# A change to a kernel

A Trainium2 kernel in raw Bass. Each change is traced through the code before it is run; then its result is given, and at the end why.

## The inputs

From the reference program:

~~~python
kernel_name = 'mk_cond_seq_d2_seqx_r4_7568c9'
~~~

The reference program's inputs, by name, type and shape:

~~~text
x: float32 [128, 64, 256]
cond_1024: float32 [128, 256]
L0_cond_mat_qkv_w: float32 [768, 256]
L0_cond_q_bias: float32 [256]
L0_cond_v_bias: float32 [256]
L0_cond_scale_mul: float32 [1, 16, 1, 1]
L0_cond_proj_w: float32 [256, 256]
L0_cond_proj_b: float32 [256]
L0_cond_ada_w: float32 [1536, 256]
L0_cond_ada_b: float32 [1536]
L0_cond_fc1_w: float32 [1024, 256]
L0_cond_fc1_b: float32 [1024]
L0_cond_fc2_w: float32 [256, 1024]
L0_cond_fc2_b: float32 [256]
L1_cond_norm_g: float32 [256]
L1_cond_norm_b: float32 [256]
L1_cond_Wq: float32 [256, 256]
L1_cond_bq: float32 [256]
L1_cond_Wk: float32 [256, 256]
L1_cond_bk: float32 [256]
L1_cond_Wv: float32 [256, 256]
L1_cond_bv: float32 [256]
L1_cond_emb_W: float32 [256, 512]
L1_cond_emb_b: float32 [512]
L1_cond_sn_g: float32 [256]
L1_cond_sn_b: float32 [256]
L1_cond_out_W: float32 [256, 256]
L1_cond_out_b: float32 [256]
~~~

## The kernel

This version passes the check below. Parts that the changes do not touch are left out, as marked.

~~~python
import math
from contextlib import ExitStack
import numpy as np
import concourse.bass as bass
from concourse import mybir
ALU = mybir.AluOpType
ACT = mybir.ActivationFunctionType
F32 = mybir.dt.float32
BF16 = mybir.dt.bfloat16
X_AXIS = mybir.AxisListType.X
P = 128
B, L, C = 128, 64, 256
H = 16
HD = C // H
D_FF = 1024
NC_ = C // P
SEQ = P // L
TILES = B // SEQ
UNROLL = 4
GROUPS = TILES // UNROLL
# ... lines 21 to 26 stand in the diff
LN2 = math.log(2.0)
# ... lines 28 to 31 left out
    def slot(self, slots):
        return self.u % slots
# ... lines 34 to 39 left out
def pipeline(eng, stages, tiles=TILES, unroll=UNROLL, reach=4):
    deepest = max(lag for lag, _ in stages)
    ahead = min(lag for lag, _ in stages)
    first = -(-(deepest + reach) // unroll)
    last = tiles // unroll + ahead // unroll
    def step(j, u, known):
        for lag, stage in stages:
            if known and not 0 <= unroll * j + u - lag < tiles:
                continue
            stage(Tile(j, u - lag, unroll))
    for s in range(unroll * (ahead // unroll), unroll * first):
        step(0, s, True)
    with eng.Fori(first, last) as j:
        for u in range(unroll):
            step(j, u, False)
    for s in range(unroll * last, tiles + deepest):
        step(0, s, True)
# ... lines 57 to 67 left out
class Shared:
    def __init__(self, nc, ctx):
        def sb(name, shape, dt):
            return ctx.enter_context(nc.sbuf_tensor(name, shape, dt))
# ... lines 72 to 75 left out
        self.eps_ln = sb("eps_ln", [P, 1], F32)
# ... lines 77 to 83 stand in the diff
        self.w_qv3 = sb("w_qv3", [P, NC_, 2 * C], F32)
        self.w_k3 = sb("w_k3", [P, NC_, C], F32)
        self.w_out3 = sb("w_out3", [P, NC_, C], F32)
        self.fc1_full = sb("fc1_full", [P, NC_, D_FF], F32)
# ... lines 88 to 98 stand in the diff
        self.b_norm3 = sb("b_norm3", [P, NC_], F32)
# ... lines 100 to 103 left out
def setup(nc, m, x, cond, qkv_w, q_bias, v_bias, scale_mul, proj_w, proj_b, ada_w, ada_b,
          fc1_w, fc1_b, fc2_w, fc2_b, norm_g, norm_b, wq, bq, wk, bk, wv, bv,
          emb_w, emb_b, sn_g, sn_b, out_w, out_b):
    with ExitStack() as ctx:
        def sb(name, shape, dt=F32):
            return ctx.enter_context(nc.sbuf_tensor(name, shape, dt))
        def sem(name):
            return ctx.enter_context(nc.semaphore(name))
# ... lines 112 to 123 left out
        head_exp = sb("head_exp", [P, H])
# ... lines 125 to 130 stand in the diff
        heads_here = sem("heads_here")
# ... lines 132 to 137 stand in the diff
        consts_made = sem("consts_made")
# ... lines 139 to 146 left out
        def row(a):
            return a[None, :].to_broadcast([P, a.shape[0]])
        def column(a):
            return a.rearrange("(k p) -> p k", p=P)
        def load(eng, loads, signal):
            for to, source in loads:
                eng.dma_start(to, source, allow_slow_non_contiguous=True).then_inc(signal, 16)
        @block.sync
        def _(sp):
# ... lines 156 to 162 stand in the diff
            sp.dma_start(m.gammas, gamma_rows[:]).then_inc(gammas_stored, 16)
# ... lines 164 to 192 stand in the diff
            pool.memset(m.eps_ln[:], 1e-6).then_inc(consts_made, 1)
            pool.memset(m.same_head[:], 1.0).then_inc(consts_made, 1)
            pool.wait_ge(consts_made, 8)
            pool.affine_select(out=m.ident[:], in_=m.ident[:], compare_op=ALU.not_equal, fill=1.0, base=0,
                               pattern=[[-1, P]], channel_multiplier=1).then_inc(consts_made, 1)
            pool.affine_select(out=band[:].rearrange("p (h e) -> p h e", e=HD),
                               in_=m.same_head[:].rearrange("p (h e) -> p h e", e=HD), compare_op=ALU.is_ge, fill=0.0,
                               base=0, pattern=[[-HD, HPC], [0, HD]], channel_multiplier=1).then_inc(consts_made, 1)
            pool.wait_ge(consts_made, 10)
            pool.affine_select(out=m.same_head[:].rearrange("p (h e) -> p h e", e=HD),
# ... lines 203 to 208 stand in the diff
            pe.wait_ge(silu_done, 1)
# ... lines 210 to 230 left out
        def _(dve):
# ... lines 232 to 235 left out
            dve.tensor_reduce(top[:], head_exp[:], X_AXIS, ALU.max).then_inc(heads_made, 1)
            dve.wait_ge(heads_made, 2)
# ... lines 238 to 243 stand in the diff
            dve.wait_ge(products, 1)
            dve.tensor_tensor(gamma_rows[:], ps[1][:], b_ada_row[:], ALU.add).then_inc(gammas_made, 1)
# ... lines 246 to 267 left out
def reuse(eng, sem, tile, slots, each=1):
    count = tile.since(slots, each)
    if count is not None:
        eng.wait_ge(sem, count)
def bank_free(eng, sem, tile, offset, each=1):
    n = tile.n + offset
    if isinstance(n, int):
        if n < 0:
            return
        n = min(n, TILES - 1)
    eng.wait_ge(sem, (n + 1) * each)
def attention_pass(nc, m, x, fc1_w):
# ... lines 280 to 282 left out
    with ExitStack() as ctx:
        def sb(name, shape, dt=F32, slots=2):
            return [ctx.enter_context(nc.sbuf_tensor(f"{name}{i}", shape, dt)) for i in range(slots)]
        def sem(name):
            return ctx.enter_context(nc.semaphore(name))
        stats = sb("stats", [P, 6])
        mean_var = sb("mean_var", [P, 2], F32, 4)
# ... lines 290 to 297 stand in the diff
        norms = sb("norms", [P, 2 * H])
        log_norms = sb("log_norms", [P, 2 * H])
        factors = sb("factors", [P, 2 * H])
        qk_hat = sb("qk_hat", [P, 2 * C])
# ... lines 302 to 307 left out
        o_t = sb("o_t", [P, NC_, P])
        gain = sb("gain", [P, C], F32, 4)
        branch = sb("branch", [P, C])
        ps_x = ctx.enter_context(nc.psum_tensor("ps_x", [P, 512], F32))
        ps_qk = ctx.enter_context(nc.psum_tensor("ps_qk", [P, 512], F32))
# ... lines 313 to 319 left out
        ps_vv, ps_y = ps_v[:, 0:C], ps_v[:, C:2 * C]
        gain_here = [sem(f"gain_here{i}") for i in range(4)]
# ... lines 322 to 331 left out
# ... lines 332 to 341 stand in the diff
        squared = sem("squared")
# ... lines 343 to 346 left out
        qk_hat_made = sem("qk_hat_made")
# ... lines 348 to 357 left out
# ... lines 358 to 364 stand in the diff
        @block.sync
# ... lines 366 to 372 stand in the diff
                                 source.rearrange("s j n -> (s j) n").to_broadcast([L, C])
                                 ).then_inc(gain_here[t.slot(4)], 16)
            def load_later(t):
# ... lines 376 to 380 left out
            def place_k(t):
# ... lines 382 to 385 left out
                for g in range(G_):
                    for r in range(2):
                        rows = slice((2 * g + r) * HD, (2 * g + r + 1) * HD)
                        sp.dma_start(
# ... lines 390 to 396 stand in the diff
        def _(pool):
# ... lines 398 to 404 left out
            def rstd_of(t):
# ... lines 406 to 408 left out
                pool.tensor_tensor(rstd[t.slot(4)][:], mean_var[t.slot(4)][:, 1:2], m.eps_ln[:], ALU.add).then_inc(var_eps_made, 1)
                pool.wait_ge(var_eps_made, t.n + 1)
                pool.tensor_tensor(rstd[t.slot(4)][:], rstd[t.slot(4)][:], m.minus_half[:, 0:1], ALU.pow).then_inc(rstd_made, 1)
            def normalise(t):
# ... lines 413 to 428 stand in the diff
# ... lines 429 to 431 left out
            def e_lo(t):
                a = t.slot(2)
                pool.wait_ge(exp_made, t.n + 1)
# ... lines 435 to 461 stand in the diff
# ... lines 462 to 464 left out
            def factor(t):
# ... lines 466 to 484 left out
            def full_exponentials(t):
# ... lines 486 to 488 left out
            def o_copy(t):
                a = t.slot(2)
                act.wait_ge(o_turned, t.n + 1)
# ... lines 492 to 514 stand in the diff
            def probs_v(t):
# ... lines 516 to 520 left out
# ... lines 521 to 527 stand in the diff
# ... lines 528 to 530 left out
            def scores(t):
# ... lines 532 to 534 left out
# ... lines 535 to 541 stand in the diff
                last.then_inc(scores_done, 1)
            def turn_qk(t):
# ... lines 544 to 546 left out
                for k in range(2 * NC_):
                    last = pe.transpose(ps_qkt[:, k * P:(k + 1) * P], qk_hat[a][:, k * P:(k + 1) * P], m.ident[:])
# ... lines 549 to 574 stand in the diff
                a = t.slot(2)
                dve.wait_ge(squared, t.n + 1)
# ... lines 577 to 579 left out
                dve.scalar_tensor_tensor(norms[a][:], norms[a][:], 1e-24, m.norm_weight[:], ALU.max, ALU.mult
                                         ).then_inc(norms_weighted, 1)
# ... lines 582 to 588 stand in the diff
                                             by_seq(m.shift1, 0, t, s), ALU.mult, ALU.add)
                last.then_inc(x1_made, 1)
            def residual(t):
# ... lines 592 to 605 stand in the diff
# ... lines 606 to 648 left out
            def hat(t):
# ... lines 650 to 652 left out
                dve.tensor_scalar(x_hat[a][:, None, :], t.rows(m.x_all), mean_var[t.slot(4)][:, 0:1], rstd[t.slot(4)][:],
                                  ALU.subtract, ALU.mult).then_inc(x_hat_made, 1)
# ... lines 655 to 669 stand in the diff
    return a.rearrange("p (h e) -> p h e", e=HD)
def over_channels(a):
    return a[:, :, None].to_broadcast([a.shape[0], a.shape[1], HD])
# ... lines 673 to 677 left out
# ... lines 678 to 684 stand in the diff
        def sb(name, shape, dt=F32, slots=2):
            return [ctx.enter_context(nc.sbuf_tensor(f"f_{name}{i}", shape, dt)) for i in range(slots)]
        def sem(name):
            return ctx.enter_context(nc.semaphore(f"f_{name}"))
# ... lines 689 to 697 left out
        gain = sb("gain", [P, T, C])
        branch = sb("branch", [P, T, C])
        ps_t = ctx.enter_context(nc.psum_tensor("f_ps_t", [P, NC_, N], F32))
        ps_h = [ctx.enter_context(nc.psum_tensor(f"f_ps_h{i}", [P, N], F32)) for i in range(4)]
        ps_y = ctx.enter_context(nc.psum_tensor("f_ps_y", [P, T, C], F32))
        gain_here = [sem(f"gain_here{i}") for i in range(2)]
# ... lines 704 to 721 left out
        branch_made = sem("branch_made")
        branch_gained = sem("branch_gained")
# ... lines 724 to 734 left out
        def _(sp):
            sp.dma_start(fc2_full[:], fc2_w.rearrange(CHUNKED, p=P)).then_inc(fc2_here, 16)
            for to, source in ((m.w_qv3[:, :, 0:C], wq), (m.w_qv3[:, :, C:2 * C], wv), (m.w_k3[:], wk), (m.w_out3[:], out_w)):
                sp.dma_start(to, source.rearrange(CHUNKED, p=P)).then_inc(m.linear_here, 16)
            sp.wait_ge(m.linear_here, 16 * 10)
        @block.gpsimd
        def _(pool):
            def shift(t):
# ... lines 743 to 746 left out
            def rstd_of(t):
# ... lines 748 to 754 left out
            def update(t):
                a = t.slot(2)
                pool.wait_ge(branch_made, t.n + 1)
                pool.wait_ge(gain_here[a], (t.j + 1) * 16 * SEQ)
                pool.tensor_tensor(branch[a][:], branch[a][:], gain[a][:], ALU.mult).then_inc(branch_gained, 1)
            def add(t):
                a = t.slot(2)
                pool.wait_ge(branch_gained, t.n + 1)
                pool.tensor_tensor(rows(t), rows(t), branch[a][:], ALU.add).then_inc(x_updated, 1)
# ... lines 764 to 847 left out
        def _(dve):
# ... lines 849 to 887 left out
            def h_low_even(t):
                a = t.slot(2)
                reuse(dve, fc2_done, t, 2, 2)
                for f in range(0, F_CHUNKS, 2):
                    dve.wait_ge(h_made, t.n * F_CHUNKS + f + 1)
                    dve.tensor_tensor(h_split[a][:, LO, f], h[f % 4][:], h_split[a][:, HI, f], ALU.subtract
                                      ).then_inc(h_lo_even, 1)
# ... lines 895 to 901 stand in the diff
        def sb(name, shape, dt=F32, slots=2):
            return [ctx.enter_context(nc.sbuf_tensor(f"l_{name}{i}", shape, dt)) for i in range(slots)]
        def ps(name, shape):
            return ctx.enter_context(nc.psum_tensor(f"l_{name}", shape, F32))
        def sem(name):
            return ctx.enter_context(nc.semaphore(f"l_{name}"))
# ... lines 908 to 911 left out
        x3_t = sb("x3_t", [P, NC_, P])
        kq = sb("kq", [P, 2 * C], F32, 4)
        k_tops = sb("k_tops", [P, NC_, SEQ])
# ... lines 915 to 921 stand in the diff
# ... lines 922 to 926 left out
        silu = sb("silu", [P, NC_, P])
        gate = sb("gate", [P, C], F32, 4)
        branch = sb("branch", [P, C])
        ps_xt = ps("ps_xt", [P, NC_, P])
        ps_qv = ps("ps_qv", [P, 2 * C])
# ... lines 932 to 934 left out
        ps_y = ps("ps_y", [P, C])
        ps_yt = ps("ps_yt", [P, NC_, P])
        ps_out = ps("ps_out", [P, C])
        gate_here = [sem(f"gate_here{i}") for i in range(4)]
# ... lines 939 to 946 left out
        qv_done = sem("qv_done")
        k_top_found = sem("k_top_found")
# ... lines 949 to 956 stand in the diff
        q_lowered = sem("q_lowered")
# ... lines 958 to 961 left out
        kq_turned = sem("kq_turned")
# ... lines 963 to 965 left out
        kv_done = sem("kv_done")
# ... lines 967 to 976 left out
# ... lines 977 to 983 stand in the diff
# ... lines 984 to 986 left out
        def q_of(a):
            return a[:, C:2 * C].rearrange("p (h e) -> p h e", e=HD)
# ... lines 989 to 996 left out
        def _(sp):
# ... lines 998 to 1011 stand in the diff
# ... lines 1012 to 1016 left out
            def softmax(t):
                a = t.slot(2)
                pool.wait_ge(sums_inverted, t.n + 1)
                pool.tensor_tensor(k_of(kq[t.slot(4)]), k_of(kq[t.slot(4)]), by_token(sums[t.slot(4)][:, 0:NK]), ALU.mult
# ... lines 1021 to 1036 stand in the diff
                pool.wait_ge(mean_made, t.n + 1)
# ... lines 1038 to 1041 left out
            def last_inverse_deviations(t):
# ... lines 1043 to 1045 left out
            def power(a, which, nth):
                width = which.stop - which.start
                pool.tensor_tensor(rstd[a][:, which], mean_var[a][:, which, 1], m.eps_norm3[:].to_broadcast([P, width]),
                                   ALU.add).then_inc(var_eps_made, 1)
# ... lines 1050 to 1061 stand in the diff
                                  ).then_inc(gate_here[t.slot(4)], 16)
            def store(t):
# ... lines 1064 to 1066 left out
            def modulate(t):
# ... lines 1068 to 1092 left out
            def k_exponentials(t):
# ... lines 1094 to 1096 left out
                for c in range(NC_):
                    for s in range(SEQ):
                        i = c * SEQ + s
                        act.activation(kq[t.slot(4)][:, i * L:(i + 1) * L], ps_k[:, c, s * L:(s + 1) * L], ACT.Exp,
                                       bias=k_shift[a][:, c, s:s + 1], accum_out=sums[t.slot(4)][:, i:i + 1]
# ... lines 1102 to 1110 stand in the diff
                reuse(act, k_done, t, 2)
# ... lines 1112 to 1127 stand in the diff
                pe.wait_ge(y_hat_made, t.n + 1)
# ... lines 1129 to 1160 left out
            def turn_kq(t):
# ... lines 1162 to 1164 left out
                for k in range(2 * NC_):
                    last = pe.transpose(ps_kq[:, k * P:(k + 1) * P], kq[t.slot(4)][:, k * P:(k + 1) * P], m.ident[:])
                last.then_inc(kq_turned, 1)
# ... lines 1168 to 1176 stand in the diff
                    for c in range(NC_):
                        last = pe.matmul(ps_k[:, to], m.w_k3[:, c, to * P:(to + 1) * P], x3_t[a][:, c],
                                         start=(c == 0), stop=(c == NC_ - 1))
                last.then_inc(k_done, 1)
            def turn_x(t):
# ... lines 1182 to 1189 left out
        def _(dve):
            def residual(t):
# ... lines 1192 to 1198 stand in the diff
# ... lines 1199 to 1201 left out
            def y_statistics(t):
# ... lines 1203 to 1224 left out
            def kq_low(t):
# ... lines 1226 to 1228 left out
            def total(t):
                dve.wait_ge(q_exp_made, t.n + 1)
                dve.wait_ge(k_exp_made, (t.n + 1) * NK)
# ... lines 1232 to 1245 stand in the diff
                if not isinstance(t.n, int):
                    dve.wait_ge(y_stats_made, t.n + 4 - Y_LAG)
# ... lines 1248 to 1250 left out
            def k_top_bias(t):
# ... lines 1252 to 1254 left out
            def k_shifts(t):
                a = t.slot(2)
                dve.wait_ge(k_top_biased, t.n + 1)
                reuse(dve, k_exp_made, t, 2, NK)
# ... lines 1259 to 1267 stand in the diff
                    dve.wait_ge(stats_made, t.n)
                reuse(dve, x_hat_made, t, 2)
                dve.bn_stats(stats[a][:], t.rows(m.x_all).rearrange("p j n -> p (j n)")).then_inc(stats_made, 1)
            def aggregate(t):
# ... lines 1272 to 1276 left out
            def hat(t):
                a = t.slot(2)
                dve.wait_ge(rstd_made, t.n + 1)
                reuse(dve, x_turned, t, 2)
# ... lines 1281 to 1289 stand in the diff
        "L1_cond_Wk", "L1_cond_bk", "L1_cond_Wv", "L1_cond_bv", "L1_cond_emb_W", "L1_cond_emb_b",
# ... lines 1291 to 1306 left out
~~~

## The check

Each version is built for the chip and then run in the instruction-level simulator with its race detector on. The run must end, and the outputs must be finite and agree with the reference within bounds. A version can fail by a data race, a semaphore race, a deadlock, NaN or inf, wrong values, a read of memory that it has not written, or a refusal by the build. The simulator fills memory that was never written with NaN and refuses most reads of bytes that still belong to an earlier tile.

## Change 1, to the kernel above

~~~diff
--- before.py
+++ after.py
@@ -21,6 +21,7 @@
 HPC = P // HD
 G_ = HPC // 2
 HI, LO = 0, 1
+SPLITS = ((HI, HI), (HI, LO), (LO, HI))
 CHUNKED = "(c p) n -> p c n"
 X_PARTS = (0, 1, 4, GROUPS)
 LOG_100 = math.log(100.0)
@@ -77,7 +78,7 @@
         self.scale1, self.shift1, self.scale2, self.shift2, self.scale3, self.shift3 = (
             sb(n, [P, NC_, B], F32) for n in ("scale1", "shift1", "scale2", "shift2", "scale3", "shift3"))
         self.gammas = nc.dram_tensor("gammas", [B, 2 * C], F32, kind="Internal").ap()
-        self.w_qkv = sb("w_qkv", [P, NC_, 3 * C], F32)
+        self.w_qkv = sb("w_qkv", [P, 2, NC_, 3 * C], BF16)
         self.w_proj = sb("w_proj", [P, NC_, C], F32)
         self.w_fc1 = sb("w_fc1", [P, 2, NC_, D_FF], BF16)
         self.w_fc2 = sb("w_fc2", [P, 2, D_FF // P, C], BF16)
@@ -88,11 +89,12 @@
         self.x_here = [ctx.enter_context(nc.semaphore(f"x_here{i}")) for i in range(3)]
         self.ff_here = ctx.enter_context(nc.semaphore("ff_here"))
         self.linear_here = ctx.enter_context(nc.semaphore("linear_here"))
-        self.b_qkv = sb("b_qkv", [P, 3 * C], F32)
-        self.b_proj = sb("b_proj", [P, C], F32)
+        self.b_qk = sb("b_qk", [P, 2 * C], F32)
         self.b_fc2 = sb("b_fc2", [P, C], F32)
-        self.b_qv3 = sb("b_qv3", [P, 2 * C], F32)
-        self.b_out3 = sb("b_out3", [P, C], F32)
+        self.ones = sb("ones", [P, P], BF16)
+        self.bias_rows = sb("bias_rows", [P, 5 * C], BF16)
+        self.rows_v, self.rows_proj, self.rows_qv3, self.rows_out3 = (
+            self.bias_rows[:, a * C:b * C] for a, b in ((0, 1), (1, 2), (2, 4), (4, 5)))
         self.b_fc1 = sb("b_fc1", [P, D_FF // P], F32)
         self.b_k3 = sb("b_k3", [P, NC_], F32)
         self.g_norm3 = sb("g_norm3", [P, NC_], F32)
@@ -125,6 +127,11 @@
         top = sb("top", [P, 1])
         scale_plus = sb("scale_plus", [P, NC_, B])
         b_sn_half = sb("b_sn_half", [P, NC_])
+        qkv_full = sb("qkv_full", [P, NC_, 3 * C])
+        bias_full = sb("bias_full", [P, 5 * C])
+        bias_rest = sb("bias_rest", [P, 5 * C])
+        bias_high = sb("bias_high", [P, 5 * C], BF16)
+        bias_mid = sb("bias_mid", [P, 5 * C], BF16)
         band = sb("band", [P, P])
         ps = [ctx.enter_context(nc.psum_tensor(f"set_ps{i}", [P, 512], F32)) for i in range(6)]
         cond_here = sem("cond_here")
@@ -132,6 +139,10 @@
         ada_here = sem("ada_here")
         emb_here = sem("emb_here")
         attention_here = sem("attention_here")
+        biases_here = sem("biases_here")
+        qkv_here = sem("qkv_here")
+        qkv_hi_made = sem("qkv_hi_made")
+        biases_split = sem("biases_split")
         silu_done = sem("silu_done")
         exp_done = sem("exp_done")
         b_halved = sem("b_halved")
@@ -156,7 +167,7 @@
             load(sp, [(cond_sb[:], cond)], cond_here)
             load(sp, [(w_ada[:], ada_w.rearrange(CHUNKED, p=P))], ada_here)
             load(sp, [(m.x_all[:, X_PARTS[0]:X_PARTS[1]], x_tiles(x)[:, X_PARTS[0]:X_PARTS[1]])], m.x_here[0])
-            load(sp, [(m.w_qkv[:], qkv_w.rearrange(CHUNKED, p=P))], attention_here)
+            load(sp, [(qkv_full[:], qkv_w.rearrange(CHUNKED, p=P))], qkv_here)
             load(sp, [(w_emb[:], emb_w.rearrange(CHUNKED, p=P))], emb_here)
             load(sp, [(m.w_proj[:], proj_w.rearrange(CHUNKED, p=P))], attention_here)
             sp.wait_ge(gammas_made, 1)
@@ -164,29 +175,31 @@
             sp.wait_ge(gammas_stored, 16)
             part = slice(X_PARTS[1], X_PARTS[2])
             load(sp, [(m.x_all[:, part], x_tiles(x)[:, part])], m.x_here[1])
-            sp.wait_ge(attention_here, 16 * 5)
+            sp.wait_ge(attention_here, 16 * 2)
         @block.scalar
         def _(act):
             load(act, [(head_scale[:], scale_mul.rearrange("a h b c -> (a b c) h").to_broadcast([P, H]))], heads_here)
+            load(act, [(bias_full[:, i * C:(i + 1) * C], row(b)) for i, b in enumerate((v_bias, proj_b, bq, bv, out_b))],
+                 biases_here)
             load(act, [(b_ada_row[:], row(ada_b[0:2 * C])), (b_ada[:], column(ada_b))], ada_here)
             load(act, [(b_emb[:], column(emb_b)), (g_sn[:], column(sn_g)), (b_sn[:], column(sn_b))], emb_here)
-            load(act, [(m.b_qkv[:, 0:C], row(q_bias)), (m.b_qkv[:, 2 * C:3 * C], row(v_bias)), (m.b_proj[:], row(proj_b))],
-                 attention_here)
+            load(act, [(m.b_qk[:, 0:C], row(q_bias))], attention_here)
             act.wait_ge(cond_here, 16)
             act.activation(cond_act[:], cond_sb[:], ACT.Silu).then_inc(silu_done, 1)
             load(act, [(m.b_fc1[:], column(fc1_b)), (m.b_fc2[:], row(fc2_b))], m.ff_here)
-            load(act, [(m.b_qv3[:, 0:C], row(bq)), (m.b_qv3[:, C:2 * C], row(bv)), (m.b_out3[:], row(out_b)),
-                       (m.b_k3[:], column(bk)), (m.g_norm3[:], column(norm_g)), (m.b_norm3[:], column(norm_b))],
+            load(act, [(m.b_k3[:], column(bk)), (m.g_norm3[:], column(norm_g)), (m.b_norm3[:], column(norm_b))],
                  m.linear_here)
             act.wait_ge(heads_made, 1)
             act.activation(head_exp[:], head_scale[:], ACT.Exp).then_inc(exp_done, 1)
             act.wait_ge(consts_made, 8)
             act.activation(m.norm_weight[:, 0:H], head_scale[:], ACT.Exp, scale=-2.0)
+            act.wait_ge(qkv_here, 16)
+            act.activation(m.w_qkv[:, HI], qkv_full[:], ACT.Copy).then_inc(qkv_hi_made, 1)
         @block.gpsimd
         def _(pool):
             pool.memset(m.ident[:], 0.0).then_inc(consts_made, 1)
             pool.memset(m.minus_half[:], -0.5).then_inc(consts_made, 1)
-            pool.memset(m.b_qkv[:, C:2 * C], 0.0).then_inc(consts_made, 1)
+            pool.memset(m.b_qk[:, C:2 * C], 0.0).then_inc(consts_made, 1)
             pool.memset(m.log_256[:], 8 * LN2).then_inc(consts_made, 1)
             pool.memset(m.norm_weight[:], 1.0).then_inc(consts_made, 1)
             pool.memset(m.eps_norm3[:], 1e-5).then_inc(consts_made, 1)
@@ -203,6 +216,9 @@
                                in_=band[:].rearrange("p (h e) -> p h e", e=HD), compare_op=ALU.is_ge, fill=0.0,
                                base=HD - 1, pattern=[[HD, HPC], [0, HD]], channel_multiplier=-1).then_inc(consts_made, 1)
             pool.wait_ge(consts_made, 11)
+            pool.memset(m.ones[:], 1.0)
+            pool.wait_ge(qkv_hi_made, 1)
+            pool.tensor_tensor(m.w_qkv[:, LO], qkv_full[:], m.w_qkv[:, HI], ALU.subtract)
         @block.tensor
         def _(pe):
             pe.wait_ge(consts_made, 9)
@@ -238,6 +254,17 @@
             dve.tensor_scalar(top[:], top[:], -80.0, 0.0, ALU.add, ALU.max).then_inc(heads_made, 1)
             dve.wait_ge(heads_made, 3)
             dve.tensor_scalar(m.minus_shift[:], top[:], -1.0, None, ALU.mult)
+            dve.memset(m.bias_rows[:], 0.0).then_inc(biases_split, 1)
+            dve.wait_ge(biases_here, 16 * 5)
+            dve.tensor_copy(bias_high[:], bias_full[:]).then_inc(biases_split, 1)
+            dve.wait_ge(biases_split, 2)
+            dve.tensor_copy(m.bias_rows[0:1], bias_full[0:1])
+            dve.tensor_tensor(bias_rest[:], bias_full[:], bias_high[:], ALU.subtract).then_inc(biases_split, 1)
+            dve.wait_ge(biases_split, 3)
+            dve.tensor_copy(bias_mid[:], bias_rest[:]).then_inc(biases_split, 1)
+            dve.tensor_copy(m.bias_rows[32:33], bias_rest[32:33])
+            dve.wait_ge(biases_split, 4)
+            dve.tensor_tensor(m.bias_rows[64:65], bias_rest[64:65], bias_mid[64:65], ALU.subtract)
             dve.wait_ge(transposed, 1)
             dve.tensor_copy(cond_t[:], ps[0][:, 0:NC_ * B].rearrange("p (c b) -> p c b", c=NC_)).then_inc(cond_t_made, 1)
             dve.wait_ge(ada_here, 16 * 3)
@@ -290,8 +317,8 @@
         rstd = sb("rstd", [P, 1], F32, 4)
         x_hat = sb("x_hat", [P, C])
         x1_t = sb("x1_t", [P, NC_, P])
-        qk = sb("qk", [P, 2 * C], F32, 4)
-        v_full = sb("v_full", [P, C], F32, 4)
+        x1_split = sb("x1_split", [P, 2, NC_, P], BF16)
+        qk = sb("qk", [P, 2 * C])
         v_split = sb("v_split", [P, 2, PAIRS, 2, HD], BF16)
         v_pairs = sb("v_pairs", [P, SEQ, 2, 2, PAIRS, VW], BF16, 4)
         squares = sb("squares", [P, 2 * C])
@@ -332,10 +359,11 @@
         x_hat_t = sem("x_hat_t")
         x1_made = sem("x1_made")
         x1_second = sem("x1_second")
+        x1_hi_made = sem("x1_hi_made")
+        x1_lo_made = sem("x1_lo_made")
         qk_done = sem("qk_done")
         qkv_done = sem("qkv_done")
         qk_biased = sem("qk_biased")
-        v_biased = sem("v_biased")
         v_hi_made = sem("v_hi_made")
         v_lo_made = sem("v_lo_made")
         v_placed = sem("v_placed")
@@ -358,7 +386,6 @@
         o_t_made = sem("o_t_made")
         proj_done = sem("proj_done")
         branch_made = sem("branch_made")
-        branch_gained = sem("branch_gained")
         x_updated = sem("x_updated")
         block = ctx.enter_context(nc.Block())
         gamma1 = m.gammas.rearrange("(j u s) n -> s j u n", s=SEQ, u=UNROLL)
@@ -366,7 +393,7 @@
         def _(sp):
             def load_gain(t):
                 if isinstance(t.n, int):
-                    reuse(sp, branch_gained, t, 4)
+                    reuse(sp, branch_made, t, 4)
                 for s in range(SEQ):
                     source = gamma1[s:s + 1, bass.ds(t.j, 1), t.u, 0:C]
                     sp.dma_start(gain[t.slot(4)][s * L:(s + 1) * L, :],
@@ -390,7 +417,7 @@
                             k_pairs[a][rows, :, :, :, g, r, :].rearrange("p a c s k -> p (a c s) k"),
                             qk_t[a][rows, 1].rearrange("p a c (s k) -> p (a c s) k", s=SEQ)
                         ).then_inc(k_pairs_here[a], 16)
-            pipeline(sp, [(4, place_k), (0, load_later), (8, load_gain)])
+            pipeline(sp, [(5, place_k), (0, load_later), (9, load_gain)])
             sp.wait_ge(x_updated, TILES)
             sp.wait_ge(m.ff_here, 16 * 3)
         @block.gpsimd
@@ -413,16 +440,16 @@
                 a = t.slot(2)
                 pool.wait_ge(factors_made, t.n + 1)
                 reuse(pool, qk_turned, t, 2)
-                pool.tensor_tensor(heads(qk_hat[a][:]), heads(qk[t.slot(4)][:]), over_channels(factors[a][:]), ALU.mult
+                pool.tensor_tensor(heads(qk_hat[a][:]), heads(qk[a][:]), over_channels(factors[a][:]), ALU.mult
                                    ).then_inc(qk_hat_made, 1)
-            def update(t):
+            def x1_low(t):
+                a = t.slot(2)
+                pool.wait_ge(x1_hi_made, t.n + 1)
+                reuse(pool, qkv_done, t, 2)
+                pool.tensor_tensor(x1_split[a][:, LO], x1_t[a][:], x1_split[a][:, HI], ALU.subtract).then_inc(x1_lo_made, 1)
+            def add(t):
                 a = t.slot(2)
                 pool.wait_ge(branch_made, t.n + 1)
-                pool.wait_ge(gain_here[t.slot(4)], (t.j + 1) * 16 * SEQ)
-                pool.tensor_tensor(branch[a][:], branch[a][:], gain[t.slot(4)][:], ALU.mult).then_inc(branch_gained, 1)
-            def add(t):
-                a = t.slot(2)
-                pool.wait_ge(branch_gained, t.n + 1)
                 pool.tensor_tensor(t.rows(m.x_all), t.rows(m.x_all), branch[a][:, None, :], ALU.add
                                    ).then_inc(x_updated, 1)
             def split_fc1(t):
@@ -435,27 +462,32 @@
                 reuse(pool, pv_done, t, 2)
                 pool.tensor_tensor(flat(e_split[a][:, LO]), flat(e_full[a][:]), flat(e_split[a][:, HI]), ALU.subtract
                                    ).then_inc(e_lo_made, 1)
-            pipeline(pool, [(4, normalise), (1, rstd_of), (10, update), (10, add), (6, e_lo), (7, split_fc1)])
+            pipeline(pool, [(5, normalise), (1, rstd_of), (11, add), (2, x1_low), (7, e_lo), (7, split_fc1)])
         @block.scalar
         def _(act):
             def modulate_second(t):
                 a = t.slot(2)
                 act.wait_ge(x1_made, t.n + 1)
-                reuse(act, qkv_done, t, 2)
+                reuse(act, x1_lo_made, t, 2)
                 for s in range(SEQ):
                     act.activation(x1_t[a][:, 1, s * L:(s + 1) * L], ps_xt[:, P + s * L:P + (s + 1) * L], ACT.Identity,
                                    bias=by_seq(m.shift1, 1, t, s), scale=by_seq(m.scale1, 1, t, s)
                                    ).then_inc(x1_second, 1)
+            def x1_high(t):
+                a = t.slot(2)
+                act.wait_ge(x1_second, (t.n + 1) * SEQ)
+                reuse(act, qkv_done, t, 2)
+                act.activation(x1_split[a][:, HI], x1_t[a][:], ACT.Copy).then_inc(x1_hi_made, 1)
             def square(t):
                 a = t.slot(2)
                 act.wait_ge(qk_biased, t.n + 1)
                 reuse(act, norms_made, t, 2)
-                act.activation(squares[a][:], qk[t.slot(4)][:], ACT.Square).then_inc(squared, 1)
+                act.activation(squares[a][:], qk[a][:], ACT.Square).then_inc(squared, 1)
             def v_hi(t):
                 a = t.slot(2)
-                act.wait_ge(v_biased, t.n + 1)
+                act.wait_ge(qkv_done, t.n + 1)
                 reuse(act, v_placed, t, 2)
-                act.activation(v_split[a][:, HI].rearrange("p k r e -> p (k r e)"), v_full[t.slot(4)][:], ACT.Copy
+                act.activation(v_split[a][:, HI].rearrange("p k r e -> p (k r e)"), ps_vv, ACT.Copy
                                ).then_inc(v_hi_made, 1)
             def logs(t):
                 a = t.slot(2)
@@ -492,23 +524,24 @@
                 reuse(act, proj_done, t, 2)
                 act.activation(o_t[a][:].rearrange("p c k -> p (c k)"), ps_ot, ACT.Copy).then_inc(o_t_made, 1)
             act.preload_act_table_set("natural_log_exp_and_others")
-            pipeline(act, [(3, square), (6, high_exponentials), (2, modulate_second), (4, split_fc1), (4, qk_hi),
-                           (6, full_exponentials), (3, logs), (3, factor), (4, v_hi), (8, o_copy)])
+            pipeline(act, [(4, v_hi), (4, square), (7, high_exponentials), (2, modulate_second), (2, x1_high),
+                           (5, split_fc1), (5, qk_hi), (7, full_exponentials), (4, logs), (4, factor), (9, o_copy)])
         @block.tensor
         def _(pe):
             def project(t):
                 a = t.slot(2)
                 pe.wait_ge(o_t_made, t.n + 1)
                 reuse(pe, branch_made, t, 1)
-                bank_free(pe, v_biased, t, 6)
+                bank_free(pe, v_lo_made, t, 6)
+                pe.matmul(ps_y, m.ones[:], m.rows_proj, start=True, stop=False)
                 for c in range(NC_):
-                    last = pe.matmul(ps_y, o_t[a][:, c, :], m.w_proj[:, c, :], start=(c == 0), stop=(c == NC_ - 1))
+                    last = pe.matmul(ps_y, o_t[a][:, c, :], m.w_proj[:, c, :], start=False, stop=(c == NC_ - 1))
                 last.then_inc(proj_done, 1)
             def turn_o(t):
                 a = t.slot(2)
                 pe.wait_ge(o_made, t.n + 1)
                 reuse(pe, o_t_made, t, 1)
-                bank_free(pe, x1_second, t, 6, SEQ)
+                bank_free(pe, x1_second, t, 7, SEQ)
                 for c in range(NC_):
                     last = pe.transpose(ps_ot[:, c * P:(c + 1) * P], o_full[a][:, c * P:(c + 1) * P], m.ident[:])
                 last.then_inc(o_turned, 1)
@@ -521,7 +554,7 @@
                 reuse(pe, o_made, t, 1)
                 for s in range(SEQ):
                     for k in range(PAIRS // 2):
-                        for i, (e, v) in enumerate(((HI, HI), (HI, LO), (LO, HI))):
+                        for i, (e, v) in enumerate(SPLITS):
                             last = pe.matmul(
                                 o_blocks[:, s, k].rearrange("p g r e -> p (g r e)"),
                                 e_split[a][:, e, s, 2 * k:2 * k + 2].rearrange("p k q -> p (k q)"),
@@ -535,7 +568,7 @@
                 for s in range(SEQ):
                     for c in range(NC_):
                         for g in range(G_):
-                            for i, (k, q) in enumerate(((HI, HI), (HI, LO), (LO, HI))):
+                            for i, (k, q) in enumerate(SPLITS):
                                 last = pe.matmul(ps_s[:, s, G_ * c + g],
                                                  k_pairs[a][:, k, c, s, g].rearrange("p r k -> p (r k)"),
                                                  qk_t[a][:, 0, q, c, s * L:(s + 1) * L], start=(i == 0), stop=(i == 2))
@@ -549,26 +582,30 @@
                 last.then_inc(qk_turned, 1)
             def qkv(t):
                 a = t.slot(2)
-                pe.wait_ge(x1_second, (t.n + 1) * SEQ)
+                pe.wait_ge(x1_lo_made, t.n + 1)
                 reuse(pe, qk_biased, t, 1)
-                for c in range(NC_):
-                    last = pe.matmul(ps_qk[:, :], x1_t[a][:, c, :], m.w_qkv[:, c, 0:2 * C],
-                                     start=(c == 0), stop=(c == NC_ - 1))
+                for i, (xs, ws) in enumerate(SPLITS):
+                    for c in range(NC_):
+                        last = pe.matmul(ps_qk[:, :], x1_split[a][:, xs, c, :], m.w_qkv[:, ws, c, 0:2 * C],
+                                         start=(i == 0 and c == 0), stop=(i == 2 and c == NC_ - 1))
                 last.then_inc(qk_done, 1)
-                reuse(pe, v_biased, t, 1)
+                reuse(pe, v_lo_made, t, 1)
                 bank_free(pe, branch_made, t, -7)
-                for c in range(NC_):
-                    last = pe.matmul(ps_vv, x1_t[a][:, c, :], m.w_qkv[:, c, 2 * C:3 * C], start=(c == 0), stop=(c == NC_ - 1))
+                pe.matmul(ps_vv, m.ones[:], m.rows_v, start=True, stop=False)
+                for i, (xs, ws) in enumerate(SPLITS):
+                    for c in range(NC_):
+                        last = pe.matmul(ps_vv, x1_split[a][:, xs, c, :], m.w_qkv[:, ws, c, 2 * C:3 * C],
+                                         start=False, stop=(i == 2 and c == NC_ - 1))
                 last.then_inc(qkv_done, 1)
             def turn_x(t):
                 a = t.slot(2)
                 pe.wait_ge(x_hat_made, t.n + 1)
                 reuse(pe, x1_second, t, 1, SEQ)
-                bank_free(pe, o_t_made, t, -7)
+                bank_free(pe, o_t_made, t, -8)
                 for c in range(NC_):
                     last = pe.transpose(ps_xt[:, c * P:(c + 1) * P], x_hat[a][:, c * P:(c + 1) * P], m.ident[:])
                 last.then_inc(x_hat_t, 1)
-            pipeline(pe, [(6, scores), (4, turn_qk), (9, project), (7, probs_v), (8, turn_o), (2, qkv), (1, turn_x)])
+            pipeline(pe, [(7, scores), (5, turn_qk), (10, project), (8, probs_v), (9, turn_o), (3, qkv), (1, turn_x)])
         @block.vector
         def _(dve):
             def reduce_norms(t):
@@ -582,7 +619,7 @@
             def modulate(t):
                 a = t.slot(2)
                 dve.wait_ge(x_hat_t, t.n + 1)
-                reuse(dve, qkv_done, t, 2)
+                reuse(dve, x1_lo_made, t, 2)
                 for s in range(SEQ):
                     at = slice(s * L, (s + 1) * L)
                     last = dve.tensor_scalar(x1_t[a][:, 0, at], ps_xt[:, at], by_seq(m.scale1, 0, t, s),
@@ -592,14 +629,14 @@
                 a = t.slot(2)
                 dve.wait_ge(proj_done, t.n + 1)
                 reuse(dve, x_updated, t, 2)
-                dve.tensor_tensor(branch[a][:], ps_y, m.b_proj[:], ALU.add).then_inc(branch_made, 1)
+                dve.wait_ge(gain_here[t.slot(4)], (t.j + 1) * 16 * SEQ)
+                dve.tensor_tensor(branch[a][:], ps_y, gain[t.slot(4)][:], ALU.mult).then_inc(branch_made, 1)
             def v_low(t):
                 a = t.slot(2)
                 dve.wait_ge(v_hi_made, t.n + 1)
                 reuse(dve, v_placed, t, 2)
-                dve.tensor_tensor(v_split[a][:, LO].rearrange("p k r e -> p (k r e)"), v_full[t.slot(4)][:],
-                                   v_split[a][:, HI].rearrange("p k r e -> p (k r e)"), ALU.subtract
-                                   ).then_inc(v_lo_made, 1)
+                dve.tensor_tensor(v_split[a][:, LO].rearrange("p k r e -> p (k r e)"), ps_vv,
+                                  v_split[a][:, HI].rearrange("p k r e -> p (k r e)"), ALU.subtract).then_inc(v_lo_made, 1)
             def place_v(t):
                 a = t.slot(2)
                 dve.wait_ge(v_lo_made, t.n + 1)
@@ -655,15 +692,12 @@
             def biases(t):
                 a = t.slot(2)
                 dve.wait_ge(qk_done, t.n + 1)
-                reuse(dve, qk_hat_made, t, 4)
-                dve.tensor_tensor(qk[t.slot(4)][:], ps_qk[:, :], m.b_qkv[:, 0:2 * C], ALU.add).then_inc(qk_biased, 1)
-                dve.wait_ge(qkv_done, t.n + 1)
-                reuse(dve, v_lo_made, t, 4)
-                dve.tensor_tensor(v_full[t.slot(4)][:], ps_vv, m.b_qkv[:, 2 * C:3 * C], ALU.add).then_inc(v_biased, 1)
+                reuse(dve, qk_hat_made, t, 2)
+                dve.tensor_tensor(qk[a][:], ps_qk[:, :], m.b_qk[:], ALU.add).then_inc(qk_biased, 1)
             for a in range(2):
                 dve.memset(k_pairs[a][:], 0.0).then_inc(k_cleared, 1)
-            pipeline(dve, [(3, biases), (2, modulate), (8, outputs), (5, place_v), (3, reduce_norms), (4, qk_lo),
-                           (1, hat), (9, residual), (-1, statistics), (0, aggregate), (4, v_low)])
+            pipeline(dve, [(4, biases), (4, v_low), (2, modulate), (9, outputs), (5, place_v), (4, reduce_norms),
+                           (5, qk_lo), (1, hat), (10, residual), (-1, statistics), (0, aggregate)])
 def half(t, each):
     return ((t.j * UNROLL + t.u) // 2 + 1) * each if isinstance(t.j, int) else (t.j * (UNROLL // 2) + t.u // 2 + 1) * each
 def heads(a):
@@ -678,7 +712,6 @@
 def feed_forward_pass(nc, m, fc2_w, wq, wk, wv, out_w):
     T = UNROLL
     BLOCKS = TILES // T
-    SPLITS = ((HI, HI), (HI, LO), (LO, HI))
     F_CHUNKS = D_FF // P
     N = T * P
     with ExitStack() as ctx:
@@ -895,7 +928,6 @@
             run(dve, [(2, scale), (1, hat), (-1, statistics), (0, aggregate), (2, x2_low), (3, h_low_even),
                       (4, residual)])
 def linear_pass(nc, m, cond, out):
-    SPLITS = ((HI, HI), (HI, LO), (LO, HI))
     Y_LAG = 8
     NK = NC_ * SEQ
     with ExitStack() as ctx:
@@ -915,7 +947,6 @@
         k_shift = sb("k_shift", [P, NC_, SEQ])
         q_tops = sb("q_tops", [P, H])
         sums = sb("sums", [P, NK + H], F32, 4)
-        v_full = sb("v_full", [P, C], F32, 4)
         v_split = sb("v_split", [P, 2, C], BF16, 4)
         kq_t = sb("kq_t", [P, 2, 2 * C], BF16, 4)
         kv = sb("kv", [P, NC_, SEQ, P])
@@ -949,8 +980,6 @@
         k_top_biased = sem("k_top_biased")
         k_shift_made = sem("k_shift_made")
         k_exp_made = sem("k_exp_made")
-        q_biased = sem("q_biased")
-        v_biased = sem("v_biased")
         v_hi_made = sem("v_hi_made")
         v_lo_made = sem("v_lo_made")
         tops_made = sem("tops_made")
@@ -977,7 +1006,6 @@
         silu_made = sem("silu_made")
         out_done = sem("out_done")
         branch_made = sem("branch_made")
-        branch_gained = sem("branch_gained")
         x_updated = sem("x_updated")
         stored = sem("stored")
         block = ctx.enter_context(nc.Block())
@@ -998,14 +1026,9 @@
             sp.wait_ge(stored, 16 * GROUPS)
         @block.gpsimd
         def _(pool):
-            def update(t):
+            def add(t):
                 a = t.slot(2)
                 pool.wait_ge(branch_made, t.n + 1)
-                pool.wait_ge(gate_here[t.slot(4)], (t.j + 1) * 16 * SEQ)
-                pool.tensor_tensor(branch[a][:], branch[a][:], gate[t.slot(4)][:], ALU.mult).then_inc(branch_gained, 1)
-            def add(t):
-                a = t.slot(2)
-                pool.wait_ge(branch_gained, t.n + 1)
                 pool.tensor_tensor(t.rows(m.x_all), t.rows(m.x_all), branch[a][:, None, :], ALU.add
                                    ).then_inc(x_updated, 1)
             def kv_low(t):
@@ -1021,16 +1044,6 @@
                                    ).then_inc(softmax_made, 1)
                 pool.tensor_tensor(q_of(kq[t.slot(4)]), q_of(kq[t.slot(4)]), over_channels(sums[t.slot(4)][:, NK:]), ALU.mult
                                    ).then_inc(softmax_made, 1)
-            def lower(t):
-                a = t.slot(2)
-                pool.wait_ge(tops_made, t.n + 1)
-                pool.tensor_tensor(q_of(kq[t.slot(4)]), q_of(kq[t.slot(4)]), over_channels(q_tops[a][:]), ALU.subtract
-                                   ).then_inc(q_lowered, 1)
-            def v_low(t):
-                pool.wait_ge(v_hi_made, t.n + 1)
-                reuse(pool, kv_done, t, 4)
-                pool.tensor_tensor(v_split[t.slot(4)][:, LO], v_full[t.slot(4)][:], v_split[t.slot(4)][:, HI],
-                                   ALU.subtract).then_inc(v_lo_made, 1)
             def inverse_deviations(t):
                 a = t.slot(2)
                 first = isinstance(t.n, int) and t.n < Y_LAG
@@ -1050,12 +1063,12 @@
                 pool.wait_ge(var_eps_made, nth)
                 pool.tensor_tensor(rstd[a][:, which], rstd[a][:, which], m.minus_half[:, 0:width], ALU.pow
                                    ).then_inc(rstd_made, 1)
-            pipeline(pool, [(5, softmax), (0, inverse_deviations), (Y_LAG, last_inverse_deviations), (4, lower),
-                            (7, kv_low), (12, update), (5, v_low), (12, add)])
+            pipeline(pool, [(5, softmax), (0, inverse_deviations), (Y_LAG, last_inverse_deviations), (7, kv_low),
+                            (12, add)])
         @block.scalar
         def _(act):
             def load_gate(t):
-                reuse(act, branch_gained, t, 4)
+                reuse(act, branch_made, t, 4)
                 for s in range(SEQ):
                     source = gates[s:s + 1, bass.ds(t.j, 1), t.u, :].rearrange("s j n -> (s j) n")
                     act.dma_start(gate[t.slot(4)][s * L:(s + 1) * L], source.to_broadcast([L, C])
@@ -1102,9 +1115,9 @@
                                        ).then_inc(k_exp_made, 1)
             def v_high(t):
                 a = t.slot(2)
-                act.wait_ge(v_biased, t.n + 1)
+                act.wait_ge(qv_done, t.n + 1)
                 reuse(act, kv_done, t, 4)
-                act.activation(v_split[t.slot(4)][:, HI], v_full[t.slot(4)][:], ACT.Copy).then_inc(v_hi_made, 1)
+                act.activation(v_split[t.slot(4)][:, HI], ps_qv[:, C:2 * C], ACT.Copy).then_inc(v_hi_made, 1)
             def affine(t):
                 a = t.slot(2)
                 act.wait_ge(x_turned, t.n + 1)
@@ -1112,16 +1125,17 @@
                 for c in range(NC_):
                     act.activation(x3_t[a][:, c], ps_xt[:, c], ACT.Identity, bias=m.b_norm3[:, c:c + 1],
                                    scale=m.g_norm3[:, c:c + 1]).then_inc(x3_made, 1)
-            pipeline(act, [(2, affine), (9, modulate), (5, kq_high), (3, k_exponentials), (4, q_exponentials), (9, tanhs), (6, kv_high),
-                           (4, v_high), (9, load_gate), (13, store)])
+            pipeline(act, [(3, v_high), (2, affine), (9, modulate), (5, kq_high), (3, k_exponentials),
+                           (3, q_exponentials), (9, tanhs), (6, kv_high), (9, load_gate), (13, store)])
         @block.tensor
         def _(pe):
             def project(t):
                 a = t.slot(2)
                 pe.wait_ge(silu_made, t.n + 1)
                 reuse(pe, branch_made, t, 1)
+                pe.matmul(ps_out[:], m.ones[:], m.rows_out3, start=True, stop=False)
                 for c in range(NC_):
-                    last = pe.matmul(ps_out[:], silu[a][:, c], m.w_out3[:, c], start=(c == 0), stop=(c == NC_ - 1))
+                    last = pe.matmul(ps_out[:], silu[a][:, c], m.w_out3[:, c], start=False, stop=(c == NC_ - 1))
                 last.then_inc(out_done, 1)
             def turn_y(t):
                 a = t.slot(2)
@@ -1168,9 +1182,10 @@
             def qkv(t):
                 a = t.slot(2)
                 pe.wait_ge(x3_made, (t.n + 1) * NC_)
-                reuse(pe, v_biased, t, 1)
+                reuse(pe, v_lo_made, t, 1)
+                pe.matmul(ps_qv[:], m.ones[:], m.rows_qv3, start=True, stop=False)
                 for c in range(NC_):
-                    last = pe.matmul(ps_qv[:], x3_t[a][:, c], m.w_qv3[:, c], start=(c == 0), stop=(c == NC_ - 1))
+                    last = pe.matmul(ps_qv[:], x3_t[a][:, c], m.w_qv3[:, c], start=False, stop=(c == NC_ - 1))
                 last.then_inc(qv_done, 1)
                 reuse(pe, k_exp_made, t, 1, NK)
                 for to in range(NC_):
@@ -1192,7 +1207,8 @@
                 a = t.slot(2)
                 dve.wait_ge(out_done, t.n + 1)
                 reuse(dve, x_updated, t, 2)
-                dve.tensor_tensor(branch[a][:], ps_out[:], m.b_out3[:], ALU.add).then_inc(branch_made, 1)
+                dve.wait_ge(gate_here[t.slot(4)], (t.j + 1) * 16 * SEQ)
+                dve.tensor_tensor(branch[a][:], ps_out[:], gate[t.slot(4)][:], ALU.mult).then_inc(branch_made, 1)
             def silus(t):
                 a = t.slot(2)
                 dve.wait_ge(tanh_made, t.n + 1)
@@ -1232,14 +1248,6 @@
                 dve.tensor_reduce(sums[t.slot(4)][:, NK:], q_of(kq[t.slot(4)]), X_AXIS, ALU.add).then_inc(sums_made, 1)
                 dve.wait_ge(sums_made, t.n + 1)
                 dve.reciprocal(sums[t.slot(4)][:], sums[t.slot(4)][:]).then_inc(sums_inverted, 1)
-            def biases(t):
-                dve.wait_ge(qv_done, t.n + 1)
-                reuse(dve, kq_turned, t, 4)
-                dve.tensor_tensor(kq[t.slot(4)][:, C:2 * C], ps_qv[:, 0:C], m.b_qv3[:, 0:C], ALU.add
-                                  ).then_inc(q_biased, 1)
-                reuse(dve, v_lo_made, t, 4)
-                dve.tensor_tensor(v_full[t.slot(4)][:], ps_qv[:, C:2 * C], m.b_qv3[:, C:2 * C], ALU.add
-                                  ).then_inc(v_biased, 1)
             def k_maxima(t):
                 a = t.slot(2)
                 dve.wait_ge(k_done, t.n + 1)
@@ -1259,9 +1267,20 @@
                 dve.tensor_tensor(k_shift[a][:], k_bias, k_tops[a][:], ALU.subtract).then_inc(k_shift_made, 1)
             def q_maxima(t):
                 a = t.slot(2)
+                dve.wait_ge(v_hi_made, t.n + 1)
                 reuse(dve, q_lowered, t, 2)
-                dve.wait_ge(q_biased, t.n + 1)
-                dve.tensor_reduce(q_tops[a][:], q_of(kq[t.slot(4)]), X_AXIS, ALU.max).then_inc(tops_made, 1)
+                dve.tensor_reduce(q_tops[a][:], ps_qv[:, 0:C].rearrange("p (h e) -> p h e", e=HD), X_AXIS, ALU.max
+                                  ).then_inc(tops_made, 1)
+            def q_lower(t):
+                a = t.slot(2)
+                dve.wait_ge(tops_made, t.n + 1)
+                reuse(dve, kq_turned, t, 4)
+                dve.tensor_tensor(q_of(kq[t.slot(4)]), ps_qv[:, 0:C].rearrange("p (h e) -> p h e", e=HD),
+                                  over_channels(q_tops[a][:]), ALU.subtract).then_inc(q_lowered, 1)
+            def v_low(t):
+                reuse(dve, kv_done, t, 4)
+                dve.tensor_tensor(v_split[t.slot(4)][:, LO], ps_qv[:, C:2 * C], v_split[t.slot(4)][:, HI],
+                                  ALU.subtract).then_inc(v_lo_made, 1)
             def statistics(t):
                 a = t.slot(2)
                 if not isinstance(t.n, int) or t.n:
@@ -1281,9 +1300,10 @@
                 dve.tensor_scalar(x_hat[a][:, None, :], t.rows(m.x_all), mean_var[a][:, 0, 0:1], rstd[a][:, 0:1],
                                   ALU.subtract, ALU.mult).then_inc(x_hat_made, 1)
             k_bias = m.b_k3[:, :, None].to_broadcast([P, NC_, SEQ])
-            pipeline(dve, [(3, biases), (Y_LAG, y_statistics), (-1, statistics), (3, k_maxima), (Y_LAG, y_aggregate), (0, aggregate),
-                           (3, k_top_bias), (6, mask), (3, k_shifts), (Y_LAG, y_hats), (5, kq_low),
-                           (0, hat), (3, q_maxima), (10, silus), (4, total), (11, residual)])
+            pipeline(dve, [(3, q_maxima), (Y_LAG, y_statistics), (3, q_lower), (-1, statistics), (3, v_low),
+                           (3, k_maxima), (Y_LAG, y_aggregate), (0, aggregate), (3, k_top_bias), (6, mask),
+                           (3, k_shifts), (Y_LAG, y_hats), (5, kq_low), (0, hat), (10, silus), (4, total),
+                           (11, residual)])
 _INS = ["x", "cond_1024", "L0_cond_mat_qkv_w", "L0_cond_q_bias", "L0_cond_v_bias", "L0_cond_scale_mul",
         "L0_cond_proj_w", "L0_cond_proj_b", "L0_cond_ada_w", "L0_cond_ada_b", "L0_cond_fc1_w", "L0_cond_fc1_b",
         "L0_cond_fc2_w", "L0_cond_fc2_b", "L1_cond_norm_g", "L1_cond_norm_b", "L1_cond_Wq", "L1_cond_bq",
~~~

### Trace

1. Inventory.
- Constants: `SPLITS` moves to module level.
- Shared: `w_qkv` becomes BF16 with HI and LO halves. `b_qkv`, `b_proj`, `b_qv3` and `b_out3` go. `b_qk`, `ones` and `bias_rows` (five 256-column parts) arrive.
- Setup: `qkv_full`, `bias_full`, `bias_rest`, `bias_high`, `bias_mid`; semaphores `biases_here`, `qkv_here`, `qkv_hi_made`, `biases_split`. The `attention_here` wait falls from 5 loads to 2. The `m.linear_here` list on ACT loses three loads.
- Attention: `x1_split` with `x1_hi_made` and `x1_lo_made`; `qk` has two slots; `v_full` and `branch_gained` go; lags move by about one; `bank_free` offsets become 7 and -8.
- Linear: `v_full`, `biases`, `update`, `lower` and Pool's `v_low` go; DVE gains `q_lower` and `v_low`; `ps_out` and `ps_qv` get a bias matmul.

2. Space. `w_qkv` was 2·768·4 = 6144 bytes per partition and is 2·2·768·2 = 6144 now. The shared biases shrink from 7168 to 2048 + 256 + 2560 = 4864. Attention drops 4096 for `qk` and 4096 for `v_full`, and adds 2048. Setup adds 6144 + 5120 + 5120 + 2560 + 2560 = 21504. Its total cannot be formed from the printed lines.

3. Bias split on DVE. `biases_split` reaches 1 with the memset of `bias_rows` and 2 with `bias_high`. `wait_ge(biases_split, 2)` precedes the write of row 0 and the subtraction. Count 3 covers `bias_rest` before `bias_mid` and row 32 read it. Count 4 covers `bias_mid` before row 64 reads it. Rows 0, 32 and 64 hold the high, middle and low parts, and all other rows are zero, so an all-ones BF16 stationary operand sums the three into every output row. The first read of `bias_full` follows `wait_ge(biases_here, 16 * 5)`, and exactly five loads increment it.

4. Do the other setup counts agree? `attention_here` now gets `w_proj` and the `q_bias` load, two, and the wait is 16·2. `consts_made` keeps its eight early increments, since the memset of `b_qk` replaces that of `b_qkv`. `qkv_here` gets one load and ACT waits for 16. Pool forms LO after `qkv_hi_made` is 1. These close.

5. `m.linear_here` was incremented by six ACT loads: bq, bv, out_b, bk, norm_g, norm_b. After the change the first three go to `bias_full` on `biases_here`, leaving `m.b_k3`, `m.g_norm3` and `m.b_norm3`: 3·16 = 48. Who waits? In the feed-forward pass the sync queue issues four loads, `(m.w_qv3[:, :, 0:C], wq), (m.w_qv3[:, :, C:2 * C], wv), (m.w_k3[:], wk), (m.w_out3[:], out_w)`, each incrementing by 16, and then runs `sp.wait_ge(m.linear_here, 16 * 10)`. No hunk touches that line. Before: 6 + 4 = 10 loads, 160. After: 3 + 4 = 7 loads, 112. The wait asks for 160.

6. Could another increment fill the missing 48? The printed old loads add up to exactly ten, matching the old constant. `load_later` is left out and its body cannot be read, but a further load there would have made the old wait looser than its constant. No hunk adds an increment to this semaphore. The sync queue therefore stays at 112 < 160 for ever, and the linear pass is not reached.

7. Does something fail earlier, in the attention pass? `x1_t`: `modulate_second` has waited on `x1_made` and `x1_high` waits `x1_second` at (t.n+1)·SEQ, so both halves are present. Pool's `x1_low` waits `x1_hi_made`. The rewrite of `x1_t` waits `x1_lo_made` for t-2, and that follows ACT's read. `x1_split` is rewritten only after `qkv_done` for t-2.

8. Bank `ps_v` holds both `ps_vv` and `ps_y`, and ACT now reads `ps_vv` while DVE reads `ps_y`. Can these meet? For a middle PE step s = 20: `project(10)` waits `v_lo_made` for tile 16, which follows ACT's `v_hi(16)`. Then `qkv(17)` waits `branch_made` for tile 10 before writing `ps_vv`. `v_hi(17)` needs `qkv_done` for 17, hence comes after `residual(10)`. The two accesses alternate strictly. On the first trips offset -7 is negative and returns, and no `project` has been issued; at the end offset 6 is clamped to the last tile.

9. The bank of `ps_xt` and `ps_ot`: at step 20 `turn_o(11)` waits `x1_second` for tile 18, and `turn_x(19)` waits `o_t_made` for 11. Both match lags 9, 2 and 1. On ACT `modulate_second(18)` precedes `o_copy(11)`, so no cycle forms.

10. `qk` with two slots: `biases(t)` at DVE step t+4 waits `qk_hat_made` for t-2, produced at Pool step t+3. The ACT square is upstream of the factors that Pool waited for. The gain reload in the loop has no direct wait: at SP step 20 it writes tile 11's slot, last used by tile 7. `place_k(15)` depends on `turn_qk(15)`, issued after `project(9)`, which waited for `branch_made` of tile 8. Tile 7's read is covered, provided the omitted first lines of `place_k` wait for the turned data.

11. Linear pass, briefly: `v_high` reads `ps_qv` after `qv_done`; DVE's `q_maxima` waits `v_hi_made` before reading the same bank; PE's rewrite waits `v_lo_made`, the last DVE read of it in queue order. Nothing here comes before step 5.

12. Weighing. The attention changes appear closed by their waits. The stale constant of ten loads against seven is certain on every schedule: the sync engine in the feed-forward block never leaves its wait. The forecast is a hang there, with an unseen space limit in setup as the smaller alternative.

Verdict before the run: it deadlocks (chance of passing: 3 in 100).

### Result

The version deadlocked.

~~~text
DeadlockException: Deadlock detected!
simulate(): machine quiescent with 5 timeline(s) still parked — deadlock:
  The program has branches, so an instruction said to be still to come may never run.
  Core 0: SP is stuck at I-7937 (UnconditionalBranch, just after kernel.py:771): linear_here (Sem104) is 112 and must be >= 160. Everything found on this core that adds to it has run; SP I-5281 (DMACopy, kernel.py:771) is the last in program order.
  Core 0: DVE is stuck at I-7947 (EventSemaphore, just before kernel.py:1289): barrier_Pool_Activation_PE_DVE_SP_release (Sem97) is 0 and must be >= 1. PL I-7952 (EventSemaphore, just before kernel.py:1061) would add 4, but comes 1 instruction after I-7951, where PL is stuck; 1 more instruction would add to it.
  Core 0: ACT is stuck at I-7943 (EventSemaphore, just before kernel.py:1126): barrier_Pool_Activation_PE_DVE_SP_release (Sem97) is 0 and must be >= 1. PL I-7952 (EventSemaphore, just before kernel.py:1061) would add 4, but comes 1 instruction after I-7951, where PL is stuck; 1 more instruction would add to it.
  Core 0: PE is stuck at I-7945 (EventSemaphore, just before kernel.py:1201): barrier_Pool_Activation_PE_DVE_SP_release (Sem97) is 0 and must be >= 1. PL I-7952 (EventSemaphore, just before kernel.py:1061) would add 4, but comes 1 instruction after I-7951, where PL is stuck; 1 more instruction would add to it.
  ... the rest is left out
~~~

## Trying a fix

Step 5 found this fault: SP is parked with linear_here at 112 against 160, its last adder being the fourth load at kernel.py:771. The other four engines stand at the block's closing barrier. The constant must become 16 * 7; restoring bias loads would undo the change.

~~~diff
--- before.py
+++ after.py
@@ -770,5 +770,5 @@
             for to, source in ((m.w_qv3[:, :, 0:C], wq), (m.w_qv3[:, :, C:2 * C], wv), (m.w_k3[:], wk), (m.w_out3[:], out_w)):
                 sp.dma_start(to, source.rearrange(CHUNKED, p=P)).then_inc(m.linear_here, 16)
-            sp.wait_ge(m.linear_here, 16 * 10)
+            sp.wait_ge(m.linear_here, 16 * 7)
         @block.gpsimd
         def _(pool):
~~~

Three ACT loads and four SP loads give 7 * 16 = 112, so the wait is met exactly when all seven have landed, and the barrier opens. The other setup waits already agree with their loads. The linear pass now runs for the first time; its moved reads of ps_qv, its gate wait and its new lags could hide a second fault, though their printed waits appear to close. Chance of passing: 84 in 100.

The patched version passed the check.

The run confirms that seven loads meet the wait and that the linear pass behind it also passes; the patched version was not run on a chip. It cures the fault: all seven transfers are still waited for, no order is added, and the change is kept whole.

## Why change 1 failed

The rule comes from the code: a wait completes only if the increments aimed at its semaphore can reach its value. Before the change, six ACT loads and four SP loads matched the constant ten exactly. A chip would hang too: the page "Debugging Trainium Hangs" of the Trainium skill lists an unsatisfiable semaphore wait as a usual cause of a kernel-level hang.

The trace in hindsight. The forecast was right, and step 5 decided it. Step 6 rested partly on the left-out body of `load_later`; the message settles that doubt, since nothing further adds to `linear_here`. Step 10 rested on the left-out first lines of `place_k`. The setup space total, open in steps 2 and 12, is settled, because the version was built and ran as far as the feed-forward pass. The patched version keeps the attention and linear schedules of steps 7 to 11 and passed the race detector, which settles them for the simulator only.

To carry over. When a change takes increments away from a semaphore, as when it moves DMA loads to another one, recount every wait on that semaphore, including waits in later passes that the diff does not touch. Here the wait on `attention_here` was lowered with its loads and the wait on `m.linear_here` was not.
